# A change to a kernel

A Trainium2 kernel in raw Bass. Each change is traced through the code before it is run; then its result is given, and at the end why.

## The inputs

The reference program's inputs, by name, type and shape:

~~~text
x: float32 [16, 128, 256]
ctx_1024: float32 [16, 128, 256]
mask_BxS2_ff1: float32 [16, 128]
L0_xattn_Wq: float32 [256, 256]
L0_xattn_bq: float32 [256]
L0_xattn_Wk: float32 [256, 256]
L0_xattn_bk: float32 [256]
L0_xattn_Wv: float32 [256, 256]
L0_xattn_bv: float32 [256]
L0_xattn_Wo: float32 [256, 256]
L0_xattn_bo: float32 [256]
L0_ffn_Wr: float32 [256, 8]
L0_ffn_rb: float32 [8]
L0_ffn_W1: float32 [8, 256, 512]
L0_ffn_W2: float32 [8, 512, 256]
L0_ffn_W3: float32 [8, 256, 512]
L0_ffn_Ws1: float32 [256, 512]
L0_ffn_Ws2: float32 [512, 256]
L0_ffn_Ws3: float32 [256, 512]
L1_xattn_Wq: float32 [256, 256]
L1_xattn_bq: float32 [256]
L1_xattn_Wk: float32 [256, 256]
L1_xattn_bk: float32 [256]
L1_xattn_Wv: float32 [256, 256]
L1_xattn_bv: float32 [256]
L1_xattn_Wo: float32 [256, 256]
L1_xattn_bo: float32 [256]
L1_ffn_router_weight: float32 [16, 256]
L1_ffn_e_bias: float32 [16]
L1_ffn_gate_w: float32 [16, 128, 256]
L1_ffn_up_w: float32 [16, 128, 256]
L1_ffn_down_w: float32 [16, 256, 128]
L1_ffn_sh_gate_w: float32 [256, 256]
L1_ffn_sh_up_w: float32 [256, 256]
L1_ffn_sh_down_w: float32 [256, 256]
~~~

## The kernel

This version passes the check below. Parts that the changes do not touch are left out, as marked.

~~~python
from contextlib import ExitStack
import numpy as np
import concourse.bass as bass
from concourse import mybir
B, S, D = 16, 128, 256
HEADS, HD = 16, 16
P = 128
KT = D // P
BLK = 4
NBLK = B // BLK
TOK = B * S
N = BLK * S
GRP = 4
NG = HEADS // GRP
# ... lines 15 to 21 left out
TILE = 256
TILES = (TOK * TOP0 + E0 * (TILE - 1)) // TILE
# ... lines 24 to 26 left out
def program(nc, x, ctxT, maskrow, tab_in, ident_in, aw, ab, arow, rw, rrow, fw, sort_in, empty_in, sorted_x, summed, out):
# ... lines 28 to 32 left out
    ctx = ExitStack()
    with ctx:
        def sb(stack, name, shape, dt):
            return stack.enter_context(nc.sbuf_tensor(name, shape, dt))
        def sem(name):
            return ctx.enter_context(nc.semaphore(name))
# ... lines 39 to 44 left out
        ident = sb(ctx, "ident", [P, P], F32)
        stats = sb(ctx, "stats", [P, 2, BLK, 6], F32)
        meanvar = sb(ctx, "meanvar", [P, NBLK, BLK, 2], F32)
        std = sb(ctx, "std", [P, NBLK, BLK], F32)
        rstd = sb(ctx, "rstd", [P, NBLK, BLK], F32)
# ... lines 50 to 55 stand in the diff
        half_col = sb(ctx, "half_col", [P, 2], F32)
        quarter_col = sb(ctx, "quarter_col", [P, 2], F32)
        q_bias = sb(ctx, "q_bias", [P, 2], F32)
        pick_col = sb(ctx, "pick_col", [P, GRP], F32)
        first_col = sb(ctx, "first_col", [P, 1], F32)
# ... lines 61 to 63 left out
        bv_row = [sb(ctx, f"bv_row{l}", [P, D], F32) for l in range(2)]
        bo_row = [sb(ctx, f"bo_row{l}", [P, D], F32) for l in range(2)]
        NE, TOPS = [E0, E1], [TOP0, TOP1]
# ... lines 67 to 79 left out
        ctx_raw = sb(at, "ctx_raw", [P, KT, N], F32)
        ctx_hi = sb(at, "ctx_hi", [P, KT, N], F32R)
        ctx_lo = sb(at, "ctx_lo", [P, KT, N], F32R)
        aw_hi = sb(at, "aw_hi", [P, 3, KT, D], F32R)
        aw_out = sb(at, "aw_out", [P, KT, D], F32)
        aw_lo = sb(at, "aw_lo", [P, 3, KT, D], F32R)
# ... lines 86 to 106 left out
        aw_raw = sb(at, "aw_raw", [P, 2, KT * D], F32)
# ... lines 108 to 142 left out
        ft.close()
        bank = [ctx.enter_context(nc.psum_tensor(f"bank{i}", [P, 512], F32)) for i in range(8)]
# ... lines 145 to 150 stand in the diff
        s_mask = sem("s_mask")
        s_vset = sem("s_vset")
        s_cols = sem("s_cols")
        s_picks = sem("s_picks")
        s_wsplit = [sem(f"s_route_split{l}") for l in range(2)]
# ... lines 156 to 162 stand in the diff
              for l in range(2)]
        FF = [stage_sems(["w_in0", "w_in1", "w_hi", "w_lo", "up", "act", "hid", "hhi", "hlo", "y", "acc",
                          "route"], l) for l in range(2)]
        RT = {n: sem(n) for n in ("rprod", "rT", "rturn", "rcopy", "rfun_in", "rfun")}
        TS = stage_sems(["const_in", "const", "pick", "rank", "idx", "scatter", "tlabel", "w_in0", "w_in1",
                         "w_in2", "w_in3", "w_hi", "w_lo",
                         "x_in0", "x_in1", "xT", "xhi", "xlo", "up", "act", "hid", "hhi", "hlo", "down", "ycopy",
                         "y_out0", "y_out1", "add"], "tile")
# ... lines 171 to 201 stand in the diff
            return it * STEPS + ls
# ... lines 203 to 215 stand in the diff
        @block.sync
        def _(sp):
# ... lines 218 to 232 stand in the diff
                sp.dma_start(mask_col[:], maskrow.rearrange("o (b t) -> (o t) b", t=S),
                             allow_slow_non_contiguous=True).then_inc(s_in, 16)
                sp.dma_start(bo_row[0][:], arow[0][1:2, :].to_broadcast([P, D])).then_inc(s_in, 16)
                sp.dma_start(bias_col[1][:], ab[1]).then_inc(s_in, 16)
                sp.dma_start(bv_row[1][:], arow[1][0:1, :].to_broadcast([P, D])).then_inc(s_in, 16)
                sp.dma_start(bo_row[1][:], arow[1][1:2, :].to_broadcast([P, D])).then_inc(s_in, 16)
                for l in range(2):
                    sp.dma_start(route_w[l][:], rw[l]).then_inc(s_in, 16)
                    sp.dma_start(route_b[l][:], rrow[l].to_broadcast([P, NE[l]])).then_inc(s_in, 16)
            for l in range(2):
                a, f, J = AT[l], FF[l], JT[l]
                if l > 0:
                    sp.wait_ge(TS["w_lo"], 2 * TILES - 2)
                    sp.dma_start(ctx_raw[:], ctxT[:, :, 0:N]).then_inc(a["ctx_in"], 16)
                    sp.wait_ge(TS["ycopy"], TILES)
                for i, w in enumerate(W_ORDER[l]):
# ... lines 249 to 255 stand in the diff
                    for q in range(2):
                        sp.wait_ge(TS[f"y_out{q}"], 32 * ((TILES + 1 - q) // 2))
                    for n in range(NBLK):
                        src = summed[1 + N * n:1 + N * (n + 1), :].rearrange("(b s) d -> s b d", s=S)
# ... lines 260 to 262 left out
                for n in range(NBLK - 1):
                    sp.wait_ge(a["ctx_lo"], n + 1)
                    sp.dma_start(ctx_raw[:], ctxT[:, :, n * N + N:n * N + 2 * N]).then_inc(a["ctx_in"], 16)
                if l == 0:
# ... lines 267 to 273 left out
                    src = empty_row[:, 0, 0:D].unsqueeze(1).to_broadcast([P, (TOK + TILE) // P, D])
# ... lines 275 to 277 left out
                for par in range(2):
# ... lines 279 to 285 stand in the diff
                        if isinstance(it, int) and it == 0:
# ... lines 287 to 289 left out
                        rows = sorted_x[ds(j * TILE, TILE), :] if not isinstance(it, int) else \
                            sorted_x[j * TILE:(j + 1) * TILE, :]
                        sp.dma_start(xs[:, q], rows.rearrange("(c p) d -> p c d", p=P)).then_inc(TS[f"x_in{q}"], 16)
# ... lines 293 to 314 left out
        def _(pool):
            def add_bias(m, n, bo, a):
                pool.wait_ge(LN["ln_xn"], 4 * (NBLK * m + n) + 4)
                rows = xres[:, BLK * n:BLK * (n + 1), :]
                nc.gpsimd.tensor_tensor(rows, rows, bo[:].unsqueeze(1).to_broadcast([P, BLK, D]),
                                        ALU.add).then_inc(a["xbo"], 1)
# ... lines 321 to 328 left out
            def context_low(a, m):
                pool.wait_ge(a["ctx_hi"], m + 1)
                nc.gpsimd.tensor_tensor(ctx_lo[:], ctx_raw[:], ctx_hi[:].bitcast(F32),
                                        ALU.subtract).then_inc(a["ctx_lo"], 1)
# ... lines 333 to 384 left out
            nc.gpsimd.memset(eps_col[:], EPS).then_inc(s_set, 1)
            nc.gpsimd.memset(zero_col[:], 0.0).then_inc(s_set, 1)
            pool.wait_ge(s_set, 2)
            def split_routers():
              for l in range(2):
                nc.gpsimd.tensor_copy(route_wr[l][:, :, 0, :], route_w[l][:]).then_inc(s_wsplit[l], 1)
                pool.wait_ge(s_wsplit[l], 1)
                nc.gpsimd.tensor_tensor(route_wr[l][:, :, 1, :], route_w[l][:],
                                        route_wr[l][:, :, 0, :].bitcast(F32), ALU.subtract).then_inc(s_wsplit[l], 1)
# ... lines 394 to 400 stand in the diff
                        nc.gpsimd.tensor_tensor(k_full[:, m % 2, r, :], qk[:, r, :], rope_b[:, r, :],
                                                ALU.subtract).then_inc(a["kk"], 1)
                    else:
                        nc.gpsimd.tensor_tensor(qk[:, r, :], qk[:, r, :], rope_b[:, r, :],
                                                ALU.subtract).then_inc(a["rot"], 1)
                def three_parts(b):
                    pool.wait_ge(a["max"], NG * (b + 1))
# ... lines 408 to 414 left out
                    nc.gpsimd.tensor_tensor(rest, full, hi, ALU.subtract).then_inc(a["low3"], 1)
# ... lines 416 to 418 left out
                    nc.gpsimd.tensor_tensor(lo, rest, mid, ALU.subtract).then_inc(a["low3"], 1)
# ... lines 420 to 422 left out
                nc.gpsimd.memset(v_full[:, :, :, :, HD], 1.0).then_inc(a["vset"], 1)
# ... lines 424 to 447 stand in the diff
                        pool.wait_ge(a["turn"], 12)
# ... lines 449 to 459 left out
        def _(act):
            def deviation(m, n):
# ... lines 462 to 475 stand in the diff
            def router_copy(l, n):
                rows = slice(0, 2 * NE[l])
# ... lines 478 to 537 left out
            for l in range(2):
                a, f, J = AT[l], FF[l], JT[l]
                def weights_high(steps):
                    for i in steps:
                        act.wait_ge(a[f"aw_in{i % 2}"], 16 * (i // 2 + 1))
                        nc.scalar.activation(aw_hi[:, W_ORDER[l][i]].rearrange("p k d -> p (k d)"), aw_raw[:, i % 2, :],
                                             ACT.Copy).then_inc(a["aw_hi"], 1)
                def context_high(m):
                    act.wait_ge(a["ctx_in"], m * 16 + 16)
                    if m:
# ... lines 548 to 554 stand in the diff
                            for h in range(2):
                                nc.scalar.activation(q_half[:, m % 2, u % 2, h, :], qk[:, u % 2, :], ACT.Copy,
                                                     scale=half_col[:, h:h + 1]).then_inc(a[f"q{u % 2}set"], 1)
# ... lines 558 to 579 left out
                def output_turned_copy(b):
                    act.wait_ge(a["oT"], b + 1)
# ... lines 582 to 600 stand in the diff
                            exponential(b, 0)
# ... lines 602 to 604 left out
                        if b < B:
                            exponential(b, 2)
# ... lines 607 to 619 stand in the diff
                        if b == 14:
                            deviation(2 * l + 1, 2)
                        if b == B:
# ... lines 623 to 651 stand in the diff
                    normal(2, 1)
                    for item in (Q0, Q1):
                        unit_out(0, item)
                    high(2, 1)
# ... lines 656 to 701 left out
        def _(dve):
# ... lines 703 to 708 left out
            def scales(m, n):
                dve.wait_ge(LN["ln_std"], (NBLK * m + n) + 1)
                nc.vector.reciprocal(rstd[:, n, :], std[:, n, :]).then_inc(LN["ln_rstd"], 1)
# ... lines 712 to 719 stand in the diff
                                            xT_hi[:, k, cols].bitcast(F32), ALU.subtract).then_inc(LN["ln_lo"], 1)
            def route(l, f):
                E, K = NE[l], TOPS[l]
                W = E + 8 - K
                done = [0]
                def link(ins):
                    done[0] += 1
                    ins.then_inc(f["route"], 1)
                    dve.wait_ge(f["route"], done[0])
# ... lines 729 to 740 left out
                else:
# ... lines 742 to 746 left out
                    best, pair = r1[0][:], r1[1][:]
# ... lines 748 to 863 left out
            def tiles_back(n):
                dve.wait_ge(s_x[n], 32)
                rows = xres[:, BLK * n:BLK * (n + 1), :]
                nc.vector.tensor_tensor(rows, xn_all[:, BLK * n:BLK * (n + 1), 0:D], rows, ALU.add).then_inc(TS["add"], 1)
                dve.wait_ge(TS["add"], n + 1)
            def acc(f, it, ls, subs, first):
                par, n = divmod(ls, NBLK)
                for sub in subs:
# ... lines 872 to 874 left out
                    rows = xres[:, BLK * n + sub, :]
# ... lines 876 to 904 left out
            def picks():
                dve.wait_ge(s_ident, 16)
                nc.vector.tensor_reduce(half_col[:], ident[:].rearrange("p (r j d) -> p j r d", r=NG, j=2), AX.XY,
                                        ALU.add).then_inc(s_cols, 1)
                strips = ident[:].rearrange("p (r c) -> p r c", r=NG)
                nc.vector.tensor_reduce(pick_col[:], strips[:, :, 0:3 * GRP].rearrange("p r (k h) -> p h r k", k=3), AX.XY,
                                        ALU.add).then_inc(s_cols, 1)
                nc.vector.tensor_reduce(first_col[:], strips[:, :, 0], AX.X, ALU.add).then_inc(s_cols, 1)
                dve.wait_ge(s_cols, 3)
                nc.vector.tensor_scalar(quarter_col[:], half_col[:], 0.25, None, ALU.mult).then_inc(s_cols, 1)
                nc.vector.tensor_copy(first_row[:], first_col[:].to_broadcast([P, P])).then_inc(s_cols, 1)
                dve.wait_ge(s_cols, 5)
            def pick_rows():
                nc.vector.tensor_copy(ident_bf[:], ident[:]).then_inc(s_picks, 1)
                nc.vector.tensor_copy(pick[:], pick_col[:].unsqueeze(2).to_broadcast([P, GRP, P])).then_inc(s_picks, 1)
            for l in range(2):
                a, f, J = AT[l], FF[l], JT[l]
# ... lines 922 to 933 stand in the diff
                    dve.wait_ge(a["proj"], u + 1)
# ... lines 935 to 954 left out
                def values(m, item):
                    h = (V0, V1).index(item)
                    if m == 0:
                        dve.wait_ge(a["vset"], 2)
                    dve.wait_ge(a["vps"], 2 * m + h + 1)
                    src = bank[unit_bank(l, m, item)]
                    for c in range(2):
                        nc.vector.tensor_tensor(v_full[:, m % 2, 2 * h + c, :, 0:HD],
                                                src[:, D * c:D * (c + 1)].rearrange("p (h d) -> p h d", h=HEADS),
                                                bv_row[l][:].rearrange("p (h d) -> p h d", h=HEADS),
                                                ALU.add).then_inc(a["v"], 1)
# ... lines 966 to 973 stand in the diff
                    for r in range(NG):
                        dve.wait_ge(a["score"], b + 1)
                        nc.vector.tensor_reduce(low_f[:, b % 2, r, :],
                                                bank[r][:].rearrange("p (h t) -> p h t", h=GRP), AX.X, ALU.max,
                                                negate=True).then_inc(a["max"], 1)
# ... lines 979 to 990 left out
                def next_statistics(n):
                    dve.wait_ge(a["xadd"], BLK * (n + 1))
# ... lines 993 to 1000 stand in the diff
                            scales(2 * l + 1, 0)
# ... lines 1002 to 1060 stand in the diff
                    tiles_back(1)
# ... lines 1062 to 1067 stand in the diff
                    tiles_back(3)
# ... lines 1069 to 1077 stand in the diff
                scales(2 * l + 1, NBLK - 1)
                low(2 * l + 1, NBLK - 1)
# ... lines 1080 to 1111 left out
        def _(pe):
            def rows_turned(m, n, k):
                pe.wait_ge(LN["ln_xn"], 4 * (NBLK * m + n) + 4)
                for t in range(BLK):
                    src = xn_all[:, BLK * n + t, 0:D] if m % 2 else xn[:, n % 2, t, :]
                    last = nc.tensor.transpose(bank[ln_bank(m, n, k)][:, P * t:P * (t + 1)],
                                               src[:, P * k:P * (k + 1)], ident[:])
                last.then_inc(LN["ln_T"], 1)
# ... lines 1120 to 1141 left out
            def down(f, J, it, ls, first):
# ... lines 1143 to 1146 left out
                for sub in range(BLK):
                    rows = slice(P * sub, P * (sub + 1))
# ... lines 1149 to 1214 left out
            def experts(l, f, J, it, first, final):
                for ls in range(STEPS):
                    if ls + 1 < STEPS:
                        up(l, f, J, it, ls + 1, first)
                    elif not final:
                        up(l, f, J, it + 1, 0, False)
                    down(f, J, it, ls, first)
# ... lines 1222 to 1228 stand in the diff
                    if item in (K0, K1):
                        pe.wait_ge(a["ctx_lo"], m + 1)
                        right = (lambda k: ctx_hi[:, k, :], lambda k: ctx_lo[:, k, :])
                    else:
                        pe.wait_ge(LN["ln_lo"], 2 * (NBLK * 2 * l + m + 1))
                        cols = slice(N * m, N * (m + 1))
                        right = (lambda k: xT_hi[:, k, cols], lambda k: xT_lo[:, k, cols])
                    products(bank[unit_bank(l, m, item)][:], (wt(aw_hi), wt(aw_lo)), right).then_inc(a["proj"], 1)
                def values(m, item):
                    pe.wait_ge(a["ctx_lo"], m + 1)
                    h = (V0, V1).index(item)
                    for c in range(2):
                        rows = slice(P * (2 * h + c), P * (2 * h + c + 1))
                        last = products(bank[unit_bank(l, m, item)][:, D * c:D * (c + 1)],
                                        (lambda k: ctx_hi[:, k, rows], lambda k: ctx_lo[:, k, rows]),
                                        (lambda k: aw_hi[:, V_W, k, :], lambda k: aw_lo[:, V_W, k, :]))
                    last.then_inc(a["vps"], 1)
                def make_item(m, item):
                    if item in (X0, X1):
                        rows_turned(2 * l, m, (X0, X1).index(item))
                    elif item in (V0, V1):
                        values(m, item)
                    else:
                        unit(m, item)
                def scores(b):
# ... lines 1254 to 1263 left out
                    for u in range(KT):
                        for h in range(2):
                            for r in range(NG):
                                rows = slice(32 * r, 32 * r + 32)
# ... lines 1268 to 1271 left out
                    if l == 1:
                        for r in range(NG):
                            rows = slice(32 * r, 32 * r + 32)
# ... lines 1275 to 1278 left out
                def scores_turned(b):
                    n, c = divmod(b, BLK)
                    if b >= 1:
                        pe.wait_ge(a["exp"], NG * b)
                    if b >= 2:
# ... lines 1284 to 1292 stand in the diff
                            rows = slice(32 * r, 32 * r + 32)
                            nc.tensor.matmul(bank[4 + r][:, 256 * u:256 * u + 256], k_full[rows, n % 2, u, cols],
                                             q_half[rows, n % 2, u, :, cols], start=(u == 0), stop=False)
                    pe.wait_ge(a["lowcopy"], b + 1)
                    for h in range(GRP):
                        for r in range(NG):
                            rows = slice(32 * r, 32 * r + 32)
# ... lines 1300 to 1302 left out
                def banks_read(m, item):
                    if item in (X0, X1):
                        pe.wait_ge(LN["ln_lo"], 2 * (NBLK * 2 * l + m) + (X0, X1).index(item) + 1)
# ... lines 1306 to 1316 stand in the diff
                                     stop=True).then_inc(a["lowT"], 1)
                def weighed(b):
                    n, c = divmod(b, BLK)
                    pe.wait_ge(a["exp"], NG * (b + 1))
# ... lines 1321 to 1350 left out
                def projected(b):
# ... lines 1352 to 1354 left out
                    else:
                        pe.wait_ge(a["exp"], NG * B)
                    if b >= 1:
                        pe.wait_ge(a["xadd"], b)
                    if b == 0:
                        pe.wait_ge(a["aw_in2"], 16)
                    for k in range(KT):
                        last = nc.tensor.matmul(bank[6][:, 0:D], oT[:, b % 2, k, :], aw_out[:, k, :],
                                                start=(k == 0), stop=(k == KT - 1))
# ... lines 1364 to 1379 stand in the diff
                        if made and b + 1 < B:
                            lows_turned(b + 1)
                        if 1 <= b <= B:
                            turned_back(b - 1)
                        if not made and b + 1 < B:
# ... lines 1385 to 1393 stand in the diff
                        if 1 <= b <= B:
# ... lines 1395 to 1410 left out
                def router_turn(n):
                    pe.wait_ge(RT["rT"], NBLK * l + n + 1)
                    for t in range(BLK):
                        at_col = 2 * E * (BLK * n + t)
                        last = nc.tensor.transpose(bank[7][:, at_col:at_col + 2 * E],
# ... lines 1416 to 1468 stand in the diff
                pe.wait_ge(a["xadd"], B)
# ... lines 1470 to 1502 left out
def kernel(**inputs):
# ... lines 1504 to 1514 left out
    arrays["ctxT"] = tiles(a["ctx_1024"].reshape(TOK, D).T)
# ... lines 1516 to 1534 left out
    rows = [np.arange(E0) * TILE, (np.arange(E0)[None, :] < np.arange(E0)[:, None]).reshape(-1), np.arange(TILES)]
# ... lines 1536 to 1544 left out
    def unit(linear, gated, out):
        return np.concatenate([flat(linear), flat(gated), flat(out)], axis=1)
# ... lines 1547 to 1561 left out
    sorted_x = nc.dram_tensor("sorted_x", (TILES * TILE, XW), _mybir.dt.float32, kind="Internal").ap()
# ... lines 1563 to 1568 left out
~~~

## The check

Each version is built for the chip and then run in the instruction-level simulator with its race detector on. The run must end, and the outputs must be finite and agree with the reference within bounds. A version can fail by a data race, a semaphore race, a deadlock, NaN or inf, wrong values, a read of memory that it has not written, or a refusal by the build. The simulator fills memory that was never written with NaN and refuses most reads of bytes that still belong to an earlier tile. The race detector takes semaphore waits and drains, with what follows from them, as order. Queue order serves between TensorE's matmuls and transposes, except in the row-tile case below; on another engine it does not order a compute instruction's write after an earlier compute instruction's read, whatever the distance. It also counts as data races, when nothing orders them, two engines on one PSUM bank and 32-partition quadrant, reads included; two matmuls from different row tiles of one tiling mode into one bank and quadrant; and two Pool instructions in which different Q7 cores both read or both write the same 16 partitions, the cores being counted from each operand's start partition. A wait on an engine's compute instruction covers its earlier compute instructions. Most reads of SBUF or PSUM bytes last written under another tensor's name are refused, padding included.

## Change 1, to the kernel above

~~~diff
--- before.py
+++ after.py
@@ -50,6 +50,7 @@
         shift = sb(ctx, "shift", [P, NBLK, BLK], F32)
         eps_col = sb(ctx, "eps_col", [P, 1], F32)
         zero_col = sb(ctx, "zero_col", [P, 1], F32)
+        spare_col = sb(ctx, "spare_col", [P, 1], F32)
         rope_tab = sb(ctx, "rope_tab", [P, 2, 2, S], F32)
         empty_row = sb(ctx, "empty_row", [P, 2, XW], F32)
         first_row = sb(ctx, "first_row", [P, P], BF16)
@@ -145,6 +146,7 @@
         s_in = sem("s_in")
         s_ident = sem("s_ident")
         s_first = sem("s_first")
+        s_bv = sem("s_bv")
         s_x = [sem(f"s_x{n}") for n in range(NBLK)]
         s_store = sem("s_store")
         s_set = sem("s_set")
@@ -156,7 +158,7 @@
         def stage_sems(names, l):
             return {n: sem(f"{n}_{l}") for n in names}
         LN = {n: sem(n) for n in ("ln_stat", "ln_var", "ln_std", "ln_rstd", "ln_xn", "ln_T", "ln_hi", "ln_lo")}
-        AT = [stage_sems(["aw_in0", "aw_in1", "aw_in2", "aw_hi", "aw_lo", "ctx_in", "ctx_hi", "ctx_lo",
+        AT = [stage_sems(["aw_in0", "aw_in1", "aw_in2", "aw_hi", "aw_lo", "aw_lov", "ctx_in", "ctx_hi", "ctx_lo",
                           "proj", "rope", "rot", "q0set", "q1set", "kk", "vps", "vset", "v",
                           "score", "max", "low3", "lowT", "lowset", "lowcopy", "turn", "exp", "pv", "ocopy", "oback", "rden", "o",
                           "oT", "ocopied", "wo", "xadd", "xbo"], l)
@@ -171,31 +173,36 @@
         def ln_bank(m, n, k):
             if m % 2:
                 return ((4, 5), (2, 3), (4, 5), (6, 5))[n][k]
-            if m == n == 0:
-                return k
-            return (6 if (m, n) in ((0, 2), (2, 0), (2, 1)) else 4) + k
+            if n < 2:
+                return ((0, 2), (6, 6))[m // 2][n] + k
+            return slot_bank(m // 2, n, (X0, X1)[k])
         NSORT = P + E0 + E0 * E0 + TILES + 1
         PAIRS = TILES // 2
-        NW = 3
         JT = [2, 1]
         Q_W, K_W, V_W = range(3)
         W_FROM = [[0, 2, 4], [0, 1, 2]]
         OUT_FROM = [5, 3]
         W_ORDER = [[K_W, Q_W, V_W], [K_W, V_W, Q_W]]
-        KV_WEIGHTS = 2
         PAIR = [r ^ 1 for r in range(32)]
         K0, K1, Q0, Q1, V0, V1, X0, X1 = "k0", "k1", "q0", "q1", "v0", "v1", "x0", "x1"
-        def build_at(l, b):
-            if b < 3:
-                return (1,) + ((K0, K1), (Q0, Q1), (V0, V1))[b]
-            m, s = (b + 1) // BLK + 1, (b + 1) % BLK
-            if l == 0:
-                if b == 6:
-                    return 3, X0, X1
-                return (m,) + ((K0, V0), (K1, V1), (Q0, Q1))[s] if m < NBLK and s < 3 else None
-            return (m,) + ((X0, X1), (K0, K1), (Q0, Q1), (V0, V1))[s] if m < NBLK else None
-        def unit_no(m, item):
-            return 4 * m + (K0, K1, Q0, Q1).index(item)
+        PLAN = [{0: ((1, K0), (1, K1)), 1: ((1, Q0), (1, Q1)), 2: ((1, V0), (1, V1)),
+                 3: ((2, K0), (2, X0)), 4: ((2, K1), (2, X1)), 5: ((2, Q0), (2, Q1)), 6: ((2, V0), (2, V1)),
+                 7: ((3, K0), (3, X0)), 8: ((3, K1), (3, X1)), 9: ((3, Q0), (3, Q1)), 10: ((3, V0),), 11: ((3, V1),)},
+                {0: ((1, Q0),), 1: ((1, Q1),), 2: ((2, X0), (2, X1)),
+                 3: ((2, K0),), 4: ((2, K1),), 5: ((2, Q0), (2, Q1)), 6: ((2, V0), (2, V1)),
+                 7: ((3, K0), (3, X0)), 8: ((3, K1), (3, X1)), 9: ((3, Q0), (3, Q1)), 10: ((3, V0),), 11: ((3, V1),)}]
+        AHEAD = [((0, K0), (0, K1), (0, Q0), (0, Q1)),
+                 ((0, K0), (0, K1), (1, K0), (1, K1), (0, Q0), (0, Q1))]
+        def items_of(l, b):
+            return PLAN[l].get(b, ())
+        UNIT_ORDER = [[p for p in AHEAD[l] + tuple(q for b in sorted(PLAN[l]) for q in PLAN[l][b])
+                       if p[1] in (K0, K1, Q0, Q1)] for l in range(2)]
+        def unit_no(l, m, item):
+            return UNIT_ORDER[l].index((m, item))
+        def slot_bank(l, m, item):
+            for pair in PLAN[l].values():
+                if (m, item) in pair:
+                    return 4 + pair.index((m, item))
         HALF = UNITS // 2
         STEPS = 2 * NBLK
         def step_no(it, ls):
@@ -203,13 +210,11 @@
         def tile_no(it, ls, j, J):
             return it * (STEPS * J) + (ls * J + j)
         def unit_bank(l, m, item):
-            if m == 0 and l == 0:
-                return {K0: 4, K1: 5, Q0: 6, Q1: 7, V0: 4, V1: 5}[item]
-            if m == 0:
+            if l == 0 and m == 0:
+                return {K0: 4, K1: 5, Q0: 6, Q1: 7, V0: 2, V1: 3}[item]
+            if l == 1 and (m == 0 or m == 1 and item in (K0, K1, V0, V1)):
                 return {K0: 0, K1: 1, V0: 2, V1: 3, Q0: 4, Q1: 5}[item]
-            if l == 1 or m == 1:
-                return {K0: 4, K1: 5, V0: 4, V1: 5, Q0: 4, Q1: 5}[item]
-            return {K0: 4, V0: 5, K1: 4, V1: 5, Q0: 4, Q1: 5}[item]
+            return slot_bank(l, m, item)
         def router_bank(n):
             return (0, 1, 4, 4)[n]
         block = ctx.enter_context(nc.Block())
@@ -218,15 +223,15 @@
             def load_x(n):
                 sp.dma_start(xres[:, BLK * n:BLK * (n + 1), :],
                              x[BLK * n:BLK * (n + 1)].rearrange("b s d -> s b d")).then_inc(s_x[n], 16)
+            sp.dma_start(ctx_raw[:], ctxT[:, :, 0:N]).then_inc(AT[0]["ctx_in"], 16)
+            sp.dma_start(aw_raw[:, 0, :], aw[0][:, W_FROM[0][W_ORDER[0][0]], :]).then_inc(AT[0]["aw_in0"], 16)
             load_x(0)
             sp.dma_start(ident[:], ident_in).then_inc(s_ident, 16)
-            sp.dma_start(ctx_raw[:], ctxT[:, :, 0:N]).then_inc(AT[0]["ctx_in"], 16)
-            sp.dma_start(aw_raw[:, 0, :], aw[0][:, W_FROM[0][W_ORDER[0][0]], :]).then_inc(AT[0]["aw_in0"], 16)
             sp.dma_start(aw_raw[:, 1, :], aw[0][:, W_FROM[0][W_ORDER[0][1]], :]).then_inc(AT[0]["aw_in1"], 16)
-            load_x(1)
             sp.dma_start(rope_tab[:], tab_in).then_inc(s_first, 16)
             sp.dma_start(bias_col[0][:], ab[0]).then_inc(s_first, 16)
-            sp.dma_start(bv_row[0][:], arow[0][0:1, :].to_broadcast([P, D])).then_inc(s_first, 16)
+            load_x(1)
+            sp.dma_start(bv_row[0][:], arow[0][0:1, :].to_broadcast([P, D])).then_inc(s_bv, 16)
             load_x(2)
             load_x(3)
             def later_constants():
@@ -249,7 +254,7 @@
                     if l == 0 and i < 2:
                         continue
                     if i >= 2:
-                        sp.wait_ge(a["aw_lo"], i - 1)
+                        sp.wait_ge(a["aw_lo"], 1)
                     sp.dma_start(aw_raw[:, i % 2, :], aw[l][:, W_FROM[l][w], :]).then_inc(a[f"aw_in{i % 2}"], 16)
                 sp.dma_start(aw_out[:].rearrange("p k d -> p (k d)"), aw[l][:, OUT_FROM[l], :]).then_inc(a["aw_in2"], 16)
                 if l == 1:
@@ -279,7 +284,8 @@
                     sp.dma_start(w_raw[:, par, 0:768 * J], fw[l][par + (0 if l else SHARED), :, :]).then_inc(f[f"w_in{par}"], 16)
                 if l == 0:
                     sp.wait_ge(LN["ln_lo"], 2 * NBLK)
-                    sp.wait_ge(a["aw_lo"], NW)
+                    sp.wait_ge(a["aw_lo"], 2)
+                    sp.wait_ge(a["aw_lov"], 1)
                     sp.dma_start(sort_c[:], sort_in).then_inc(TS["const_in"], 16)
                     def tile_x(it, q):
                         j = it * 2 + q
@@ -394,7 +400,7 @@
             for l in range(2):
                 a, f = AT[l], FF[l]
                 def rotate(m, item):
-                    u = unit_no(m, item)
+                    u = unit_no(l, m, item)
                     pool.wait_ge(a["rope"], 3 * u + 3)
                     r = u % 2
                     if item in (K0, K1):
@@ -424,24 +430,28 @@
                 pool.wait_ge(a["vset"], 2)
                 pool.wait_ge(a["lowset"], 1)
                 if l == 0:
-                    context_low(a, 0)
-                    for item in (K0, K1, Q0, Q1):
+                    rotate(0, K0)
+                    pool.wait_ge(a["aw_hi"], 3)
+                    nc.gpsimd.tensor_tensor(aw_lo[:, V_W].rearrange("p k d -> p (k d)"), aw_raw[:, 0, :],
+                                            aw_hi[:, V_W].rearrange("p k d -> p (k d)").bitcast(F32),
+                                            ALU.subtract).then_inc(a["aw_lov"], 1)
+                    for item in (K1, Q0, Q1):
                         rotate(0, item)
+                context_low(a, 1)
                 three_parts(0)
-                context_low(a, 1)
                 for b in range(B):
                     if b + 1 < B:
                         three_parts(b + 1)
-                    made = build_at(l, b)
-                    for item in made[1:] if made and l == 0 else ():
-                        if item in (K0, K1, Q0, Q1):
-                            rotate(made[0], item)
-                    if b in ((2, 5), (2, 6))[l]:
+                    if b in ((2, 6), (0, 6))[l]:
                         context_low(a, 2 + b // 4)
                     if b == 1 and l == 0:
                         pool.wait_ge(s_in, 16 * 9)
-                    if b in (1, 3, 5, 10):
-                        add_bias(2 * l, (1, 3, 5, 10).index(b), bo_row[l], a)
+                    if b in (1, 3, 7, 10):
+                        add_bias(2 * l, (1, 3, 7, 10).index(b), bo_row[l], a)
+                    if l == 0:
+                        for m, item in items_of(l, b):
+                            if item in (K0, K1, Q0, Q1):
+                                rotate(m, item)
                     if l == 0 and b == 11:
                         split_routers()
                     if b == 13:
@@ -462,14 +472,16 @@
                 act.wait_ge(LN["ln_var"], 4 * (NBLK * m + n) + 4)
                 nc.scalar.activation(std[:, n, :], meanvar[:, n, :, 1], ACT.Sqrt,
                                      bias=eps_col[:]).then_inc(LN["ln_std"], 1)
+            def root_table():
+                nc.scalar.activation(spare_col[:], eps_col[:], ACT.Sqrt)
             def normal(m, n):
                 act.wait_ge(LN["ln_rstd"], 2 * (NBLK * m + n) + 2)
                 for t in range(BLK):
                     dst = xn_all[:, BLK * n + t, 0:D] if m % 2 else xn[:, n % 2, t, :]
                     nc.scalar.activation(dst, xres[:, BLK * n + t, :], ACT.Identity, bias=shift[:, n, t:t + 1],
                                          scale=rstd[:, n, t:t + 1]).then_inc(LN["ln_xn"], 1)
-            def high(m, n):
-                for k in range(KT):
+            def high(m, n, halves=range(KT)):
+                for k in halves:
                     act.wait_ge(LN["ln_T"], 2 * (NBLK * m + n) + k + 1)
                     nc.scalar.activation(xT_hi[:, k, N * n:N * (n + 1)], bank[ln_bank(m, n, k)][:],
                                          ACT.Copy).then_inc(LN["ln_hi"], 1)
@@ -548,7 +560,7 @@
                         act.wait_ge(a["vps"], 2 * m)
                     nc.scalar.activation(ctx_hi[:], ctx_raw[:], ACT.Copy).then_inc(a["ctx_hi"], 1)
                 def unit_out(m, item):
-                    u = unit_no(m, item)
+                    u = unit_no(l, m, item)
                     if l == 0:
                         if item in (Q0, Q1):
                             act.wait_ge(a["rot"], 2 * m + (u % 2) + 1)
@@ -582,19 +594,15 @@
                     nc.scalar.activation(oT[:, b % 2].rearrange("p k t -> p (k t)"), bank[7][:, 0:KT * P],
                                          ACT.Copy).then_inc(a["ocopied"], 1)
                 def attend():
-                    context_high(1)
                     low_copy(0)
                     for b in range(B + 2):
-                        made, before = build_at(l, b), build_at(l, b - 1) if b else None
                         if b >= 2:
                             output_turned_copy(b - 2)
-                        for item in before[1:] if before and l == 0 else ():
-                            if item in (Q0, Q1):
-                                unit_out(before[0], item)
-                        if b == 5:
-                            normal(2 * l, 3)
-                        if l == 1 and b == 1:
-                            normal(2, 2)
+                        for m, item in items_of(l, b - 1):
+                            if l == 0 and item in (Q0, Q1):
+                                unit_out(m, item)
+                        if b in ((3, 5), (1, 4))[l]:
+                            normal(2 * l, 2 + b // 4)
                         if b in (14, 15, B):
                             normal(2 * l + 1, b - 14)
                         if b < B:
@@ -607,13 +615,16 @@
                             exponential(b, 3)
                         if b + 1 < B:
                             low_copy(b + 1)
-                        for item in made[1:] if made and l == 1 else ():
-                            if item in (K0, K1, Q0, Q1):
-                                unit_out(made[0], item)
-                        if made and made[1] == X0:
-                            high(2 * l, made[0])
-                        if b in ((2, 5), (2, 6))[l]:
+                        if b in ((2, 6), (0, 6))[l]:
                             context_high(2 + b // 4)
+                        for m, item in items_of(l, b):
+                            if l == 1 and item in (K0, K1, Q0, Q1):
+                                unit_out(m, item)
+                            elif item in (X0, X1):
+                                high(2 * l, m, [(X0, X1).index(item)])
+                        if l == 0 and b == 0:
+                            deviation(0, 2)
+                            deviation(0, 3)
                         if b == 12:
                             deviation(2 * l + 1, 0)
                             deviation(2 * l + 1, 1)
@@ -623,29 +634,30 @@
                             high(2 * l + 1, 0)
                             high(2 * l + 1, 1)
                 if l == 0:
+                    root_table()
+                    context_high(0)
+                    weights_high([0])
                     deviation(0, 0)
                     normal(0, 0)
-                    context_high(0)
-                    weights_high(range(2))
+                    weights_high([1])
                     high(0, 0)
+                    weights_high([2])
+                    for item in (Q0, Q1):
+                        unit_out(0, item)
+                    context_high(1)
                     deviation(0, 1)
                     normal(0, 1)
-                    weights_high(range(2, NW))
                     high(0, 1)
-                    for item in (Q0, Q1):
-                        unit_out(0, item)
-                    deviation(0, 2)
-                    deviation(0, 3)
-                    normal(0, 2)
-                    high(0, 2)
                 else:
                     context_high(0)
-                    weights_high(range(KV_WEIGHTS))
-                    weights_high(range(KV_WEIGHTS, NW))
+                    weights_high(range(3))
                     for item in (K0, K1):
                         unit_out(0, item)
+                    context_high(1)
                     deviation(2, 0)
                     normal(2, 0)
+                    for item in (K0, K1):
+                        unit_out(1, item)
                     act.wait_ge(s_vset, 3)
                     high(2, 0)
                     deviation(2, 1)
@@ -712,8 +724,8 @@
                 dve.wait_ge(LN["ln_rstd"], 2 * (NBLK * m + n) + 1)
                 nc.vector.scalar_tensor_tensor(out=shift[:, n, :], in0=meanvar[:, n, :, 0], scalar=-1.0,
                                                in1=rstd[:, n, :], op0=ALU.mult, op1=ALU.mult).then_inc(LN["ln_rstd"], 1)
-            def low(m, n):
-                for k in range(KT):
+            def low(m, n, halves=range(KT)):
+                for k in halves:
                     dve.wait_ge(LN["ln_hi"], 2 * (NBLK * m + n) + k + 1)
                     cols = slice(N * n, N * (n + 1))
                     nc.vector.tensor_tensor(xT_lo[:, k, cols], bank[ln_bank(m, n, k)][:],
@@ -922,12 +934,13 @@
                 def weights_low(steps):
                     for i in steps:
                         w = W_ORDER[l][i]
+                        done = a["aw_lov"] if w == V_W else a["aw_lo"]
                         dve.wait_ge(a["aw_hi"], i + 1)
                         nc.vector.tensor_tensor(aw_lo[:, w].rearrange("p k d -> p (k d)"), aw_raw[:, i % 2, :],
                                                 aw_hi[:, w].rearrange("p k d -> p (k d)").bitcast(F32),
-                                                ALU.subtract).then_inc(a["aw_lo"], 1)
+                                                ALU.subtract).then_inc(done, 1)
                 def unit_build(m, item):
-                    u = unit_no(m, item)
+                    u = unit_no(l, m, item)
                     r, q = u % 2, item in (Q0, Q1)
                     if l == 1 and item != Q0:
                         return
@@ -966,8 +979,14 @@
                 def made_item(m, item):
                     if item in (V0, V1):
                         values(m, item)
+                    elif item in (X0, X1):
+                        low(2 * l, m, [(X0, X1).index(item)])
                     else:
                         unit_build(m, item)
+                def context_low():
+                    dve.wait_ge(a["ctx_hi"], 1)
+                    nc.vector.tensor_tensor(ctx_lo[:], ctx_raw[:], ctx_hi[:].bitcast(F32),
+                                            ALU.subtract).then_inc(a["ctx_lo"], 1)
                 def lowest(b):
                     if b >= 2:
                         dve.wait_ge(a["low3"], 4 * (b - 1))
@@ -993,8 +1012,11 @@
                     statistics(2 * l + 1, n)
                 def attend():
                     for b in range(B + 2):
-                        if 1 <= b < B - 1:
+                        if b < B - 1:
                             lowest(b + 1)
+                        if l == 0 and b == 1:
+                            scales(0, 2)
+                            scales(0, 3)
                         if b in (10, 11, 14):
                             next_statistics((10, 11, 14).index(b))
                         if b == 13:
@@ -1002,59 +1024,51 @@
                             scales(2 * l + 1, 1)
                         if b == 15:
                             scales(2 * l + 1, 2)
-                        made = build_at(l, b)
-                        if made and made[1] == X0:
-                            made = None
+                        made = items_of(l, b)
                         if 1 <= b <= B:
                             output(b - 1)
                         if made:
-                            made_item(made[0], made[1])
+                            made_item(*made[0])
                         if b >= 2:
                             residual(b - 2)
-                        if made:
-                            made_item(made[0], made[2])
-                        if build_at(l, b) and made is None:
-                            low(2 * l, build_at(l, b)[0])
+                        if len(made) > 1:
+                            made_item(*made[1])
                         if b == B:
                             low(2 * l + 1, 0)
                             low(2 * l + 1, 1)
                 if l == 0:
+                    context_low()
+                    weights_low([0])
                     dve.wait_ge(s_x[0], 16)
                     statistics(0, 0)
                     scales(0, 0)
-                    weights_low(range(2))
+                    picks()
+                    dve.wait_ge(s_first, 16 * 2)
+                    unit_build(0, K0)
+                    weights_low([1])
                     low(0, 0)
-                    picks()
+                    for item in (K1, Q0, Q1):
+                        unit_build(0, item)
+                    dve.wait_ge(s_bv, 16)
+                    for item in (V0, V1):
+                        values(0, item)
                     dve.wait_ge(s_x[1], 16)
                     statistics(0, 1)
-                    dve.wait_ge(s_first, 16 * 3)
-                    unit_build(0, K0)
+                    pick_rows()
                     scales(0, 1)
-                    for item in (K1, Q0, Q1):
-                        unit_build(0, item)
+                    lowest(0)
                     low(0, 1)
                     for n in range(2, NBLK):
                         dve.wait_ge(s_x[n], 16)
                         statistics(0, n)
-                    weights_low(range(2, NW))
-                    lowest(0)
-                    for n in range(2, NBLK):
-                        scales(0, n)
-                    pick_rows()
-                    for item in (V0, V1):
-                        values(0, item)
-                    low(0, 2)
-                    lowest(1)
                 else:
-                    dve.wait_ge(a["ctx_hi"], 1)
-                    nc.vector.tensor_tensor(ctx_lo[:], ctx_raw[:], ctx_hi[:].bitcast(F32),
-                                            ALU.subtract).then_inc(a["ctx_lo"], 1)
-                    weights_low(range(KV_WEIGHTS))
+                    context_low()
+                    weights_low(range(2))
                     first_constants()
                     pick_rows()
                     tiles_back(0)
                     statistics(2, 0)
-                    weights_low(range(KV_WEIGHTS, NW))
+                    weights_low([2])
                     scales(2, 0)
                     for item in (V0, V1):
                         values(0, item)
@@ -1062,6 +1076,7 @@
                     statistics(2, 1)
                     low(2, 0)
                     scales(2, 1)
+                    values(1, V0)
                     tiles_back(2)
                     statistics(2, 2)
                     unit_build(0, Q0)
@@ -1069,9 +1084,9 @@
                     statistics(2, 3)
                     lowest(0)
                     low(2, 1)
+                    values(1, V1)
                     scales(2, 2)
                     scales(2, 3)
-                    lowest(1)
                 attend()
                 next_statistics(NBLK - 1)
                 low(2 * l + 1, 2)
@@ -1222,7 +1237,7 @@
             for l in range(2):
                 a, f, J = AT[l], FF[l], JT[l]
                 def unit(m, item):
-                    u = unit_no(m, item)
+                    u = unit_no(l, m, item)
                     w, r = (K_W, Q_W)[item in (Q0, Q1)], u % 2
                     def wt(part):
                         return lambda k: part[:, w, k, P * r:P * (r + 1)]
@@ -1284,9 +1299,8 @@
                         pe.wait_ge(a["ocopied"], b - 1)
                     if b >= 3:
                         pe.wait_ge(a["xadd"], b - 2)
-                    made = build_at(l, b - 1) if b else None
-                    for item in made[1:] if made else ():
-                        banks_read(made[0], item)
+                    for m, item in items_of(l, b - 1):
+                        banks_read(m, item)
                     cols = slice(S * c, S * (c + 1))
                     for u in range(KT):
                         for r in range(NG):
@@ -1306,11 +1320,11 @@
                     elif item in (V0, V1):
                         pe.wait_ge(a["v"], 4 * m + 2 * (V0, V1).index(item) + 2)
                     elif l == 0:
-                        pe.wait_ge(a["rope"], 3 * unit_no(m, item) + 2)
+                        pe.wait_ge(a["rope"], 3 * unit_no(l, m, item) + 2)
                     elif item in (K0, K1):
-                        pe.wait_ge(a["kk"], 2 * m + unit_no(m, item) % 2 + 1)
+                        pe.wait_ge(a["kk"], 2 * m + unit_no(l, m, item) % 2 + 1)
                     else:
-                        pe.wait_ge(a[f"q{unit_no(m, item) % 2}set"], 2 * m + 2)
+                        pe.wait_ge(a[f"q{unit_no(l, m, item) % 2}set"], 2 * m + 2)
                 def lows_turned(b):
                     pe.wait_ge(a["low3"], 4 * (b + 1))
                     nc.tensor.matmul(bank[1][:, 0:P], low_col[:, b % 2, :], ident_bf[:], start=True,
@@ -1364,16 +1378,18 @@
                     last.then_inc(a["wo"], 1)
                 def attend():
                     for b in range(B + 2):
-                        made = build_at(l, b)
+                        made = items_of(l, b)
                         if 1 <= b < B - 1:
                             scores(b + 1)
                         if b < B:
                             scores_turned(b)
+                        if b == 0:
+                            scores(1)
                         if 1 <= b <= B:
                             weighed(b - 1)
                         if made:
                             pe.wait_ge(a["exp"], NG * b + 1)
-                            make_item(made[0], made[1])
+                            make_item(*made[0])
                         if b == B:
                             for k in range(KT):
                                 rows_turned(2 * l + 1, 0, k)
@@ -1385,9 +1401,9 @@
                             lows_turned(b + 1)
                         if b >= 2:
                             projected(b - 2)
-                        if made:
+                        if len(made) > 1:
                             pe.wait_ge(a["exp"], NG * b + 2)
-                            make_item(made[0], made[2])
+                            make_item(*made[1])
                         if b == B:
                             for k in range(KT):
                                 rows_turned(2 * l + 1, 1, k)
@@ -1416,53 +1432,60 @@
                                                    act_sb[0:2 * E, n % 2, P * t:P * (t + 1)], ident[0:2 * E, 0:2 * E])
                     last.then_inc(RT["rturn"], 1)
                 if l == 0:
+                    pe.wait_ge(a["aw_lo"], 1)
+                    unit(0, K0)
                     pe.wait_ge(s_ident, 16)
                     for k in range(KT):
                         rows_turned(0, 0, k)
+                    unit(0, K1)
                     pe.wait_ge(a["aw_lo"], 2)
+                    unit(0, Q0)
+                    unit(0, Q1)
+                    pe.wait_ge(a["aw_lov"], 1)
+                    values(0, V0)
+                    values(0, V1)
+                    pe.wait_ge(s_cols, 5)
+                    banks_read(0, V0)
+                    banks_read(0, V1)
+                    scores(0)
+                    for k in range(KT):
+                        pe.wait_ge(a["max"], NG)
+                        rows_turned(0, 1, k)
+                    pe.wait_ge(s_picks, 2 * l + 2)
+                    lows_turned(0)
                     for item in (K0, K1, Q0, Q1):
-                        unit(0, item)
-                    for k in range(KT):
-                        banks_read(0, (K0, K1)[k])
-                        rows_turned(0, 1, k)
+                        banks_read(0, item)
+                    banks_read(1, X0)
+                    banks_read(1, X1)
                 else:
-                    pe.wait_ge(a["aw_lo"], KV_WEIGHTS)
-                    for item in (K0, K1, V0, V1):
-                        make_item(0, item)
+                    pe.wait_ge(a["aw_lo"], 1)
+                    make_item(0, K0)
+                    make_item(0, K1)
+                    pe.wait_ge(a["aw_lov"], 1)
+                    make_item(0, V0)
+                    make_item(0, V1)
+                    for item in (K0, K1):
+                        banks_read(0, item)
+                        make_item(1, item)
                     for k in range(KT):
                         rows_turned(2, 0, k)
-                    pe.wait_ge(a["aw_lo"], NW)
+                    banks_read(0, V0)
+                    make_item(1, V0)
+                    pe.wait_ge(a["aw_lo"], 2)
                     unit(0, Q0)
                     unit(0, Q1)
                     for k in range(KT):
                         banks_read(0, (X0, X1)[k])
                         rows_turned(2, 1, k)
-                pe.wait_ge(s_cols, 5)
-                for item in (K0, K1, Q0, Q1, X0, X1):
-                    banks_read(0, item)
-                if l == 0:
-                    scores(0)
-                    pe.wait_ge(a["aw_lo"], NW)
-                    for item, rows in ((V0, X0), (V1, X1)):
-                        banks_read(1, rows)
-                        values(0, item)
-                    for k in range(KT):
-                        rows_turned(0, 2, k)
-                    pe.wait_ge(s_picks, 2 * l + 2)
-                    lows_turned(0)
-                    scores(1)
-                    banks_read(0, V0)
                     banks_read(0, V1)
-                    banks_read(2, X0)
-                    banks_read(2, X1)
-                else:
-                    banks_read(0, V0)
-                    banks_read(0, V1)
+                    make_item(1, V1)
+                    pe.wait_ge(s_cols, 5)
+                    for m, item in ((0, Q0), (0, Q1), (0, X0), (0, X1), (1, K0), (1, K1), (1, V0), (1, V1)):
+                        banks_read(m, item)
                     pe.wait_ge(s_vset, 3)
                     scores(0)
                     pe.wait_ge(s_picks, 2 * l + 2)
                     lows_turned(0)
-                    scores(1)
                     banks_read(1, X0)
                     banks_read(1, X1)
                 attend()
~~~

### Trace

1. The hunks in order.
 - `spare_col` [P,1] and semaphores `s_bv` and `aw_lov` are added.
 - `ln_bank` changes for even m. `build_at` becomes the tables `PLAN`, `AHEAD` and `UNIT_ORDER`; `unit_no` now takes l; `slot_bank` gives bank 4 or 5; `unit_bank` changes.
 - SP: load order changes, `bv_row[0]` moves to `s_bv`, the third weight load waits `aw_lo` 1, and `sort_c` waits `aw_lo` 2 and `aw_lov` 1.
 - Pool: V's low weights for l=0, `context_low` from m=1, rotations after `three_parts(b + 1)`, bias at b 1, 3, 7, 10.
 - ACT: `root_table`, `high` by halves, a new prologue, and `normal`, `deviation` and `context_high` moved.
 - DVE: `low` by halves, `context_low` in both layers, new prologues, `lowest(1)` moved into `attend`.
 - PE: new prologues, `scores(1)` after `scores_turned(0)`, and items taken from `PLAN`.

2. `spare_col` and `root_table`. The ACT Sqrt reads `eps_col`, which Pool memsets with `s_set`. Whether ACT waits on `s_set` first is in left-out lines. `spare_col` is written once and never read, and both operands are legal SBUF columns. The printed lines show no fault.

3. Weight counts. In layer 0 `W_ORDER` is K, Q, V. DVE does `weights_low([0])` and `([1])`, so `aw_lo` reaches 2, and Pool increments `aw_lov` once. Does SP overwrite `aw_raw[:, 0]` too soon? Step 2 reuses slot 0, and `aw_lo` 1 follows DVE's read, which followed ACT's `aw_hi` 1. In layer 1 the order is K, V, Q: step 0 gives `aw_lo` 1, step 1 `aw_lov` 1, step 2 `aw_lo` 2. Slot 0 again waits for step 0. PE's waits of 1, 1 and 2 match.

4. Unit numbers. `UNIT_ORDER[0]` is m=0 K0, K1, Q0, Q1, then the same for each later m, so u = 4m + index. `UNIT_ORDER[1]` starts (0,K0), (0,K1), (1,K0), (1,K1), (0,Q0), (0,Q1), (1,Q0), (1,Q1). PE issues that order: four K units and then two Q in the prologue, (1,Q0) at b=0, (1,Q1) at b=1. `proj` counts match and the parity u % 2 is preserved.

5. Layer 0 prologue on PE. K0 goes to bank 4, rows to banks 0 and 1, K1 to 5, Q0/Q1 to 6/7 after `ln_lo` 2, and V0/V1 to 2/3 after `aw_lov` 1. `scores(0)` writes banks 0 to 3. Is each one free? Banks 0 and 1 were read by `low(0, 0)`, covered by `ln_lo` 2; banks 2 and 3 by `banks_read(0, V0)` and `(0, V1)`, `v` 2 and 4. DVE runs both values before `lowest(0)`, so those waits can be met. Rows for m=1 then reuse banks 2/3 after `max` reaches `NG`, which closes that reuse.

6. Cross-engine progress in layer 0. Pool's V subtraction waits `aw_hi` 3. ACT reaches `weights_high([2])` after `high(0, 0)`, which needs PE's rows and `normal(0, 0)`, which needs DVE's `scales(0, 0)`. None of these needs Pool beyond its initial work. Afterwards Pool rotates K1, Q0 and Q1, ACT's `unit_out` follows, and `vps` 2 frees `context_high(1)`. No cycle.

7. Loop trips. At b=0 DVE's `lowest(1)` waits `score` 2; PE first runs `scores_turned(0)`, whose `lowcopy` 1 comes from ACT's `low_copy(0)`, then `scores(1)`. That is met. At b=3 in layer 0, (2,K0) is made after `scores_turned(3)`, the last reader of `k_full` slot 0, so its `proj` wait covers that read. (2,X0) needs `ln_xn` 12, which ACT's `normal(0, 2)` gives at the start of b=3. At b=11 (3,V1) is made, before `weighed(12)` at b=13. `slot_bank` uses banks 4 and 5 after `exp` NG*b+1 and NG*b+2.

8. Context in layer 1. `context_high(2)` at b=0 waits `vps` 4, from (1,V0) and (1,V1) in the prologue. Those wait `ctx_lo` 2 from Pool's `context_low(a, 1)`, which waits `ctx_hi` 2, which needs only `vps` 2. SP's next load waits `ctx_lo` 2. These counts close.

9. Banks in the layer 1 prologue. K(0) uses 0/1, V(0) 2/3, and K(1) uses 0/1 after `kk` 1 and 2. (1,V0) uses bank 2 after `v` 2, (1,V1) bank 3 after `v` 4. Rows use 6/7, the second pair after `ln_lo` 17 and 18. Q(0) uses 4/5. No collision.

10. Can PE reach `scores(0)` in layer 1? Before it, PE runs
 `for m, item in ((0, Q0), (0, Q1), (0, X0), (0, X1), (1, K0), (1, K1), (1, V0), (1, V1)): banks_read(m, item)`.
 For V that is `pe.wait_ge(a["v"], 4 * m + 2 * (V0, V1).index(item) + 2)`. For (1,V1) the value is 4 + 2 + 2 = 8.
 `a["v"]` is incremented by DVE's `values`, twice a call. `values(0, V0)`, `values(0, V1)` and `values(1, V0)` bring it to 6. Only `values(1, V1)` gives 7 and 8.

11. DVE's order there is `tiles_back(3)`, `statistics(2, 3)`, `lowest(0)`, `low(2, 1)`, `values(1, V1)`. `lowest(0)` begins with `dve.wait_ge(a["score"], b + 1)`, which is `score` 1. Could another instruction give that count? `score` is per layer, and the first `scores` call of layer 1 is the `scores(0)` behind PE's wait for `v` 8. DVE waits for `score` 1 before it can issue `values(1, V1)`; PE waits for `v` 8 before it can issue `scores(0)`. The Trainium skill calls the VectorE queue strict FIFO and says matmuls start in program order, so neither engine can pass its wait. The cycle closes on every schedule.

12. Layer 0 has no such crossing: its values precede `lowest(0)`, and `banks_read(1, X0)` and `(1, X1)` come after `scores(0)`. Layer 1 likewise places `banks_read(1, X0)` after `scores(0)`, matching DVE's `low(2, 1)` after `lowest(0)`. Only (1,V1) is waited for too early.

13. Ranking. The certain fault is the wait cycle between PE and DVE in the layer 1 prologue. The unprinted `s_set` order for `root_table` is only an open point, and the bank and slot reuses traced are ordered. The forecast is that layer 0 and its experts run, then DVE stops at `score` 1 and PE at `v` 8: a deadlock.

Verdict before the run: it deadlocks (chance of passing: 3 in 100).

### Result

The version deadlocked.

~~~text
DeadlockException: Deadlock detected!
simulate(): machine quiescent with 33 timeline(s) still parked — deadlock:
  core 0 I-151: parked on SemWait { wait: SyncWait { sync_type: semaphore, id: 168, ant_name: Some("ctx_lo_1"), wait_mode: sem_ge_imm, wait_value: Some(3), wait_reg: None }, receive_overhead_ns: 0 }
  core 0 I-1910: parked on SemWait { wait: SyncWait { sync_type: semaphore, id: 181, ant_name: Some("lowT_1"), wait_mode: sem_ge_imm, wait_value: Some(1), wait_reg: None }, receive_overhead_ns: 8 }
  core 0 I-3409: parked on SemWait { wait: SyncWait { sync_type: semaphore, id: 178, ant_name: Some("score_1"), wait_mode: sem_ge_imm, wait_value: Some(1), wait_reg: None }, receive_overhead_ns: 7 }
[cut]
~~~

## Trying a fix

Steps 10 and 11 found this fault: DVE's `lowest(0)` is the line parked on `score_1` 1, ahead of `values(1, V1)`. With (1, V1) made in bank 3 ahead of `scores(0)`, bank 3 must be read before `scores(0)` writes it, so PE's wait for `v` 8 is right where it stands; the change is made in the DVE order.

~~~diff
--- before.py
+++ after.py
@@ -1083,7 +1083,7 @@
                     tiles_back(3)
                     statistics(2, 3)
+                    values(1, V1)
                     lowest(0)
                     low(2, 1)
-                    values(1, V1)
                     scales(2, 2)
                     scales(2, 3)
~~~

PE issues (1, V1) before `scores(0)`, after waits that DVE's earlier work satisfies, so `vps` 4 arrives, `v` reaches 8, and `scores(0)` then gives `score` 1. The total of `v` is unchanged and no space is added. `low(2, 1)` stays before the scales, and PE waits for it only after `scores(0)`. The remaining risk is a fault in layer 1's attention loop that the deadlock hid, partly in left-out waits; the traced counts close, so a pass is likely. Chance of passing: 86 in 100.

The patched version passed the check.

The pass confirms that `values(1, V1)` ahead of `lowest(0)` ends the deadlock; the patched version was not run on a chip. It cures the fault with no order beyond what bank 3 needs, and gives up only DVE's choice of `lowest(0)` first. By the printed waits a place just before `statistics(2, 3)` would serve too; that was not run. The forecast's "waits that DVE's earlier work satisfies" is too narrow: `rows_turned` also waits for `ln_xn`, which ACT's `normal(2, 1)` gives.

## Why change 1 failed

The deciding rule comes from the code: each engine's stream holds the increment that the other awaits. Before the change these lines were safe because layer 1 made its m=1 values inside `attend`, and PE's `banks_read` waits ahead of `scores(0)` covered items of m=0 alone. A chip would hang too (not run), since its engines follow their own streams and meet only through semaphores.

The trace in hindsight. The forecast was right, and steps 10 and 11 decided it: their counts hold on a recount.

Step 8 is false where it says `ctx_hi` 2 "needs only `vps` 2": `context_high(1)` also waits for `ctx_in` 1 * 16 + 16 = 32, from the load that SP issues after `ctx_lo` 1. That wait can be met, and the message's `ctx_lo_1` 3 fits a count already at 2.

Step 2 left the order of `eps_col` before `root_table` to left-out lines. The patched version keeps both, so the check found no fault there. Semaphores of layer 1 in the message support step 13's forecast that layer 0's part is passed.

To carry over. When a prologue is reordered on two engines, list for each wait placed before a producing call (here `scores(0)`) the instruction that supplies its last increment, and check that this instruction does not depend on that same call's result, either by a wait ahead of it on its own engine, as here, or by a chain of waits through other engines.
